# Two-layer graph network with layer norm, typed edges and GRU update

A Trainium2 kernel in Tile, and a series of changes to it. Each change is traced through the code, then its result is given.

`by_matrix` turns the sorted edge list into per-window fields, counts edge types and degrees, and normalises the node rows in chunks of seven blocks into `tab1`. It then makes one pass per entry of `FRONT`, 25 in all, and a last one that builds nothing. Each of the 25 builds a bf16 adjacency slab, and each pass after the first multiplies the previous slab with `tab1` in 105 accumulating matmuls, the wide pieces coming from three `wide1` slots. Slabs are stored to `adj_d` and read back over `BACK` for the second layer and the GRU, and `general` recomputes everything under `tc.If(bad)`. Tile supplies the semaphores and slots, `manual_schedule` holds the engines it lists to code order, and Python generators advanced by `run` decide how the stages interleave in that order.

## The inputs

The reference program's inputs, by name, type and shape:

~~~text
x: float32 [6250, 128]
src: int32 [206250]
dst: int32 [206250]
edge_type_9: int32 [206250]
L0_gnn_W: float32 [128, 128]
L0_gnn_b: float32 [128]
L1_gnn_W_msg: float32 [128, 128]
L1_gnn_b_msg: float32 [128]
L1_gnn_edge_embed: float32 [9, 128]
L1_gnn_W_ih: float32 [384, 128]
L1_gnn_W_hh: float32 [384, 128]
L1_gnn_b_ih: float32 [384]
L1_gnn_b_hh: float32 [384]
~~~

## The kernel

This version passes the check below. Parts that the changes do not touch are left out, as marked.

~~~python
import itertools
from contextlib import ExitStack
import concourse.bass as bass
import concourse.tile as tile
from concourse import mybir
from concourse.bass import ds
from concourse.masks import make_identity
from concourse._compat import with_exitstack
F32 = mybir.dt.float32
BF16 = mybir.dt.bfloat16
F32R = mybir.dt.float32r
I32 = mybir.dt.int32
I16 = mybir.dt.int16
AF = mybir.ActivationFunctionType
ALU = mybir.AluOpType
AX = mybir.AxisListType
PSUM = bass.MemoryType.PSUM
DRAM = bass.MemoryType.DRAM
P = 128
N = 6250
NB = 49
NP = NB * P
H = 128
TYPES = 9
E = 206250
GT = 16
NG = 101
NT = NG * GT
CB = 7
NCH = NB // CB
EPS = 1e-5
HALF = P // 2
WP = 125
WB = 25
ROWS = 3
GB = 4
NW = NP // 2
TW = 32
SPAN = 32
CODES = NB + 1
DC = 2 * P
FRONT = [(0, P)] + [(d, DC) for d in range(P, NP, DC)]
HP = 7
SPL = 3
LEVELS = 4
BY_ACT = (0, 2, 4, 6)
NARROW = 1
BACK = [(0, 3 * P)] + [(d, min(4 * P, NP - d)) for d in range(3 * P, NP, 4 * P)]
def spread(n, k):
    return [n * (i + 1) // k for i in range(k)]
def general(tc, bad_i, x, src, dst, etype, w0T, b0, wmsgT, b_msg, emb, wihT, whhT, b_ih, b_hh, out):
# ... lines 52 to 55 left out
    with tc.If(bad), ExitStack() as ctx:
        dram = ctx.enter_context(tc.tile_pool(name="g_dram", bufs=1, space=DRAM))
        one = ctx.enter_context(tc.tile_pool(name="g_one", bufs=1))
        psp = ctx.enter_context(tc.tile_pool(name="g_ps", bufs=1, space=PSUM))
        xg = dram.tile([NP, H], F32, name="xg")
        hg = dram.tile([NP, H], F32, name="hg")
        table = dram.tile([NP, H], F32, name="table_g")
        outg = dram.tile([NP, H], F32, name="outg")
        counts = dram.tile([NP, TYPES], F32, name="counts_g")
        ident = one.tile([P, P], F32, name="g_ident")
        make_identity(nc, ident)
        ones = one.tile([P, P], F32, name="g_ones")
        nc.vector.memset(ones, 1.0)
        eps = one.tile([P, 1], F32, name="g_eps")
        nc.vector.memset(eps, EPS)
        iota = one.tile([P, P], F32, name="g_iota")
        nc.gpsimd.iota(iota, pattern=[[1, P]], base=0, channel_multiplier=0,
                       allow_small_or_imprecise_dtypes=True)
        starts = one.tile([P, NB], F32, name="g_starts")
        nc.gpsimd.iota(starts, pattern=[[P, NB]], base=0, channel_multiplier=0,
                       allow_small_or_imprecise_dtypes=True)
        w0 = one.tile([P, H], F32, name="g_w0")
        wmsg = one.tile([P, H], F32, name="g_wmsg")
        wih = one.tile([P, 3 * H], F32, name="g_wih")
        whh = one.tile([P, 3 * H], F32, name="g_whh")
        rows_b = one.tile([1, 5 * H], F32, name="g_rows_b")
        bhh_row = one.tile([1, 2 * H], F32, name="g_bhh_row")
        emb_sb = one.tile([TYPES, H], F32, name="g_emb")
        bmsg_sb = one.tile([TYPES, H], F32, name="g_bmsg")
# ... lines 85 to 99 left out
        zero = one.tile([P, H], F32, name="g_zero")
# ... lines 101 to 103 left out
        deg = one.tile([P, NB], F32, name="g_deg")
        nc.vector.memset(deg, 0.0)
        low_i = one.tile([P, GT], I32, name="g_low_i")
        idx = one.tile([P, GT], I32, name="g_idx")
        to_i = one.tile([P, GT], I32, name="g_to_i")
        typ_i = one.tile([P, GT], I32, name="g_typ_i")
        val = one.tile([P, GT], F32, name="g_val")
        hot = one.tile([P, GT, P], F32, name="g_hot")
        hot_n = one.tile([P, GT, NB], F32, name="g_hot_n")
        def one_hot(to, values, n):
            nc.vector.tensor_tensor(
                to,
                values.unsqueeze(2).to_broadcast([P, GT, n]),
                iota[:, :n].unsqueeze(1).to_broadcast([P, GT, n]),
                ALU.is_equal,
            )
        with tc.For_i(0, NG) as g:
# ... lines 121 to 127 left out
            ps = psp.tile([P, NB], F32, name="g_deg_ps")
# ... lines 129 to 131 left out
        norm = one.tile([P, NB], F32, name="g_norm")
# ... lines 133 to 135 left out
        xb = one.tile([P, H], F32, name="g_xb")
        f = one.tile([P, H], F32, name="g_f")
        st = one.tile([P, 6], F32, name="g_st")
        mv = one.tile([P, 2], F32, name="g_mv")
        rstd = one.tile([P, 1], F32, name="g_rstd")
        def layernorm():
            nc.vector.bn_stats(st, xb)
            nc.vector.bn_aggr(mv, st)
            nc.scalar.activation(rstd, mv[:, 1:2], AF.Sqrt, bias=eps)
            nc.vector.reciprocal(rstd, rstd)
            nc.vector.tensor_scalar(f, xb, mv[:, 0:1], 0.0, op0=ALU.subtract, op1=ALU.max)
            nc.vector.tensor_scalar(f, f, rstd, None, op0=ALU.mult)
# ... lines 148 to 152 left out
        rows = one.tile([P, GT, H], F32, name="g_rows")
        acc = one.tile([P, P], F32, name="g_acc")
        tacc = one.tile([P, TYPES], F32, name="g_tacc")
        hot_t = one.tile([P, GT, TYPES], F32, name="g_hot_t")
        def sums_to(w, of, types):
# ... lines 158 to 160 left out
            with tc.For_i(0, NG) as g:
# ... lines 162 to 172 left out
                ps = psp.tile([P, P], F32, name="g_acc_ps")
# ... lines 174 to 176 left out
                if types:
# ... lines 178 to 180 left out
                    pt = psp.tile([P, TYPES], F32, name="g_typ_ps")
# ... lines 182 to 184 left out
        with tc.For_i(0, NB) as w:
# ... lines 186 to 188 left out
            ps = psp.tile([P, H], F32, name="g_l0_ps")
# ... lines 190 to 196 left out
        cnt = one.tile([P, TYPES], F32, name="g_cnt")
        cntT = one.tile([TYPES, P], F32, name="g_cntT")
        hT = one.tile([P, P], F32, name="g_hT")
        msg = one.tile([P, P], F32, name="g_msg")
        rz = one.tile([P, 2 * H], F32, name="g_rz")
        n = one.tile([P, H], F32, name="g_n")
        with tc.For_i(0, NB) as w:
# ... lines 204 to 207 left out
            pt = psp.tile([P, P], F32, name="g_turn")
            nc.tensor.transpose(pt[:TYPES, :], cnt, ident)
            nc.vector.tensor_copy(cntT, pt[:TYPES, :])
            pm = psp.tile([P, P], F32, name="g_msg_ps")
# ... lines 212 to 214 left out
            ph = psp.tile([P, P], F32, name="g_turn")
            nc.tensor.transpose(ph, f, ident)
            nc.vector.tensor_copy(hT, ph)
            pg = psp.tile([P, 4 * H], F32, name="g_gates")
# ... lines 219 to 251 left out
):
# ... lines 253 to 255 left out
    const = ctx.enter_context(tc.tile_pool(name="const", bufs=1))
    early = ctx.enter_context(ExitStack())
    dram = ctx.enter_context(tc.tile_pool(name="dram", bufs=1, space=DRAM))
    flat = dram.tile([NT + 1, 2 * 4 * HALF], I16, name="flat")
    types_d = dram.tile([SPL * TYPES, NP], BF16, name="types_d")
    adj_d = [dram.tile([P, NB, n], BF16, name=f"adj_d{c}") for c, (_, n) in enumerate(BACK)]
    ident = const.tile([P, P], F32, name="ident")
    make_identity(nc, ident)
    ident_b = const.tile([P, P], BF16, name="ident_b")
    nc.vector.tensor_copy(ident_b, ident)
    ones = const.tile([P, P], F32, name="ones")
    nc.vector.memset(ones, 1.0)
    eps = const.tile([P, 1], F32, name="eps")
    nc.vector.memset(eps, EPS)
    iota = const.tile([P, P + 1], BF16, name="iota")
    nc.gpsimd.iota(iota, pattern=[[1, P + 1]], base=0, channel_multiplier=0,
                   allow_small_or_imprecise_dtypes=True)
    iota_1 = const.tile([P, P], BF16, name="iota_1")
    nc.vector.tensor_copy(iota_1, iota[:, 1:])
    xs = const.tile([P, NB, H], F32, name="xs")
    rstd = const.tile([P, NB], F32, name="rstd")
    sh = const.tile([P, NB], F32, name="sh")
    b0_b = const.tile([P, H], F32, name="b0_b")
    w0_sb = const.tile([P, H], F32, name="w0_sb")
    bih = const.tile([P, 3], F32, name="bih")
    bhh = const.tile([P, 3], F32, name="bhh")
    brz = const.tile([P, 2], F32, name="brz")
    emb_s = const.tile([SPL * TYPES, H], BF16, name="emb_s")
    reach = const.tile([P, NB], F32, name="reach")
    leave = const.tile([P, NB, len(BACK)], F32, name="leave")
    once = early.enter_context(tc.tile_pool(name="once", bufs=1))
    lo_t = once.tile([P, NW, 2], BF16, name="lo_t")
    code_t = once.tile([P, NW, 2], BF16, name="code_t")
    for t in (lo_t, code_t):
        nc.vector.memset(t[:, WP * WB :, :], 0.0)
    hot = [early.enter_context(tc.tile_pool(name="hot_a", bufs=1))]
    turns = itertools.count()
    def one_hot(to, twice, of):
        n, m = to.shape[1:]
        nc.vector.tensor_tensor(
            to.rearrange("p j (k t) -> p j k t", t=2),
            twice.unsqueeze(2).to_broadcast([P, n, m // 2, 2]),
            of[:, :m].rearrange("p (k t) -> p k t", t=2).unsqueeze(1).to_broadcast([P, n, m // 2, 2]),
            ALU.is_equal,
        )
    def hots(w0, place=None):
        if place is None:
            pool = hot[next(turns) % 2]
            hot_l = pool.tile([P, TW, P], BF16, name="hot_l")
            hot_c = pool.tile([P, TW, CODES], BF16, name="hot_c")
        else:
            hot_l = place[:, : TW * P].rearrange("p (t n) -> p t n", n=P)
            hot_c = place[:, TW * P : TW * (P + CODES)].rearrange("p (t n) -> p t n", n=CODES)
        one_hot(hot_l, lo_t[:, w0 : w0 + TW, :], iota)
        one_hot(hot_c, code_t[:, w0 : w0 + TW, :], iota_1)
        return hot_l, hot_c
    def run(steps, n):
        for _ in range(n):
            if next(steps, "end") == "end":
                return
    work = early.enter_context(tc.tile_pool(name="work", bufs=2, reuse_waits="tile"))
    adj_odd = early.enter_context(tc.tile_pool(name="adj_odd", bufs=1, reuse_waits="tile"))
    first_place = adj_odd.tile([P, NB, DC], BF16, name="adj").rearrange("p n d -> p (n d)")
    adj_first = first_place[:, : NB * P].rearrange("p (n d) -> p n d", d=P)
    with tc.tile_pool(name="pro", bufs=1) as pro, tc.manual_schedule(
        engines={mybir.EngineType.PE, mybir.EngineType.Activation, mybir.EngineType.DVE}
    ):
        look = ExitStack()
        raw = look.enter_context(tc.tile_pool(name="raw", bufs=1, side="right"))
        pps = look.enter_context(tc.tile_pool(name="turn_ps", bufs=6, space=PSUM))
        dps = look.enter_context(tc.tile_pool(name="row_ps", bufs=1, space=PSUM))
        heads = pro.tile([NG, GT], I32, name="heads")
        dst_i = raw.tile([P, NT], I32, name="dst_i")
        src_i = raw.tile([P, NT], I32, name="src_i")
        typ_i = raw.tile([P, NT], I32, name="typ_i")
        nc.sync.dma_start(out=heads, in_=dst[0, :].rearrange("(g t) -> g t", t=GT))
        nc.sync.dma_start(out=dst_i, in_=dst)
        nc.scalar.dma_start(out=src_i, in_=src)
        nc.sync.dma_start(out=typ_i, in_=etype)
        nc.vector.memset(xs[:, full, :], 0.0)
        for c in range(NCH):
            lo, hi = c * CB, min((c + 1) * CB, full)
            nc.sync.dma_start(
                out=xs[:, lo:hi, :], in_=x[lo * P : hi * P, :].rearrange("(b p) f -> p b f", p=P)
            )
        nc.sync.dma_start(out=xs[:tail, full, :], in_=x[full * P : N, :])
        emb_bmsg = work.tile([P, DC // P, H], F32, name="y", bufs=1)
        emb_f, bmsg_f = emb_bmsg[:TYPES, 0, :], emb_bmsg[:TYPES, 1, :]
        starts = raw.tile([NG, P], F32, name="starts")
        nc.gpsimd.iota(starts, pattern=[[2 * WB, P]], base=0, channel_multiplier=0,
                       allow_small_or_imprecise_dtypes=True)
        nodes = pro.tile([P, WB], F32, name="nodes")
        nc.gpsimd.iota(nodes, pattern=[[2, WB]], base=0, channel_multiplier=2 * WB,
                       allow_small_or_imprecise_dtypes=True)
        one_b = pro.tile([P, 1], BF16, name="one_b")
        nc.vector.memset(one_b, 1.0)
        less = raw.tile([NG, GT, P], BF16, name="less")
# ... lines 353 to 358 left out
        base_ps = dps.tile([P, 1], F32, name="base_ps")
        for j in range(GT):
            nc.tensor.matmul(base_ps, less[:, j, :], one_b[:NG, :], start=(j == 0), stop=(j == GT - 1))
        dst_f = raw.tile([P, NT], F32, name="dst_f")
        nc.scalar.copy(dst_f, dst_i)
        low_i = raw.tile([P, NT], I32, name="low_i")
        nc.vector.tensor_scalar(low_i, src_i, P - 1, None, op0=ALU.bitwise_and)
        base = pro.tile([P, 1], F32, name="base")
        nc.vector.tensor_scalar(base, base_ps, 1.0, float(NT - SPAN + 1), op0=ALU.max, op1=ALU.min)
        nc.vector.tensor_scalar(base, base, -1.0, None, op0=ALU.add)
        base_i = pro.tile([P, 2], I32, name="base_i")
        for h in range(2):
            nc.vector.tensor_scalar(base_i[:, h : h + 1], base, float(h * HALF * NT), None, op0=ALU.add)
        span = pro.tile([P, 2, SPAN], I32, name="span")
        for h in range(2):
            nc.gpsimd.indirect_dma_start(
                out=span[:, h, :],
                out_offset=None,
                in_=dst.rearrange("p t -> (p t)").unsqueeze(1),
                in_offset=bass.IndirectOffsetOnAxis(ap=base_i[:, h : h + 1], axis=0),
            )
        nc.vector.tensor_scalar(base, base, 2.0, -1.0, op0=ALU.mult, op1=ALU.add)
        low_b = raw.tile([P, NT], BF16, name="low_b")
        nc.scalar.copy(low_b, low_i)
        nc.vector.tensor_scalar(src_i, src_i, 7, None, op0=ALU.logical_shift_right)
        code_b = raw.tile([P, NT], BF16, name="code_b")
        nc.scalar.copy(code_b, src_i)
        typ_b = raw.tile([P, NT], BF16, name="typ_b")
        nc.vector.tensor_scalar(typ_b, typ_i, 0.0, float(TYPES - 1), op0=ALU.max, op1=ALU.min)
        row_i = pro.tile([P, WB], I32, name="row_i")
        nc.vector.memset(row_i, 0.0)
        pick = raw.tile([WB, 2 * WP - WB], F32, name="pick")
        nc.gpsimd.memset(pick, 0.0)
        nc.gpsimd.tensor_copy(pick[:, WP - WB : WP], ident[:WB, :WB])
        is_less = raw.tile([P, WB, 2 * SPAN], BF16, name="is_less")
        row = pro.tile([P, WB], F32, name="row")
        def search():
            nc.vector.tensor_tensor(
                is_less,
                span.rearrange("p h t -> p (h t)").unsqueeze(1).to_broadcast([P, WB, 2 * SPAN]),
                nodes.unsqueeze(2).to_broadcast([P, WB, 2 * SPAN]),
                ALU.is_lt,
            )
        def search_sums():
            nc.vector.tensor_reduce(row, is_less, AX.X, ALU.add)
            nc.vector.tensor_scalar(row, row, base, 0.0, op0=ALU.add, op1=ALU.max)
            nc.vector.tensor_scalar(row, row, float(4 * HALF), None, op0=ALU.mult)
        st = pro.tile([P, NB, 6], F32, name="st")
        stats_left = iter(range(NB))
        def stats(n):
            for b in itertools.islice(stats_left, n):
                nc.vector.bn_stats(st[:, b, :], xs[:, b, :])
        def last_of_search():
            split = WP // WB
            row_ps = dps.tile([P, P], F32, name="row_ps")
            nc.tensor.transpose(row_ps[:WB, :], row, ident)
            row_t = raw.tile([WB, P], F32, name="row_t")
            nc.vector.tensor_copy(row_t, row_ps[:WB, :])
            stats(11)
            row2_ps = dps.tile([P, P], F32, name="row_ps")
            for r in range(split):
# ... lines 420 to 427 left out
        turned = raw.tile([P, NT // P + 1, 2, 4, HALF], I16, name="turned")
        for k0 in range(0, NT // P + 1, 4):
            k1 = min(k0 + 4, NT // P + 1)
            n = min(P, NT - k0 * P)
            for i, given in ((0, dst_f), (3, low_b), (2, typ_b), (1, code_b)):
                ps = pps.tile([P, 4, P], F32, name="turn")
                for k in range(k0, k1):
                    n = min(P, NT - k * P)
                    cols = slice(k * P, k * P + n)
                    nc.tensor.matmul(
                        ps[:n, k - k0, :],
                        given[:, cols],
                        ident if given is dst_f else ident_b,
                        start=True,
                        stop=True,
                    )
                to = turned[:n, k0:k1, :, i, :]
                halves = ps[:n, : k1 - k0, :].rearrange("p k (h j) -> p k h j", h=2)
                if i in (1, 2):
                    nc.vector.tensor_scalar(to, halves, 1.0, None, op0=ALU.add)
                else:
                    nc.scalar.copy(to, halves)
            if k0 == 0:
                search()
                stats(4)
            if k0 == 4:
                search_sums()
            if n == P:
                nc.sync.dma_start(
                    out=flat[k0 * P : k1 * P, :].rearrange("(k p) e -> p k e", p=P),
                    in_=turned[:, k0:k1].rearrange("p k h f e -> p k (h f e)"),
                )
            else:
                nc.sync.dma_start(out=flat[k0 * P : NT, :], in_=turned[:n, k0].rearrange("p h f e -> p (h f e)"))
        last_of_search()
        far = raw.tile([1, 4 * P], I16, name="far")
        nc.gpsimd.memset(far, -2.0)
        nc.sync.dma_start(out=flat[NT : NT + 1, :], in_=far)
        look.close()
        tab1_p = early.enter_context(tc.tile_pool(name="tab1_p", bufs=1, side="right"))
        tab1 = [
            tab1_p.tile([P, SPL, CB, H], BF16, name=f"tab1_{q}")
            if q < NARROW
            else tab1_p.tile([P, 2, CB, H], F32R, name=f"tab1_{q}")
            for q in range(NCH)
        ]
        look = ExitStack()
        wnd = look.enter_context(tc.tile_pool(name="wnd", bufs=2))
        pps = look.enter_context(tc.tile_pool(name="turn_ps", bufs=5, space=PSUM))
        tps = look.enter_context(tc.tile_pool(name="sums_ps", bufs=2, space=PSUM))
        dps = look.enter_context(tc.tile_pool(name="deg_ps", bufs=1, space=PSUM))
# ... lines 479 to 485 left out
        mine = [pro.tile([P, WB * ROWS, 2], I16, name=f"mine{d}") for d in range(2)]
        for d in range(2):
            nc.gpsimd.iota(mine[d].rearrange("p (b r) t -> p b r t", r=ROWS),
                           pattern=[[2 * WP, WB], [0, ROWS], [0, 2]], base=d, channel_multiplier=2,
                           allow_small_or_imprecise_dtypes=True)
        rows3 = SPL * TYPES
        both = 32 + rows3
        first_level = TYPES - LEVELS
        levels = pro.tile([P, LEVELS], F32, name="levels")
# ... lines 495 to 497 left out
        sel = pro.tile([P, TYPES, both], BF16, name="sel")
        nc.gpsimd.memset(sel, 0.0)
        top = pro.tile([1, both], BF16, name="top")
# ... lines 501 to 510 left out
        ones_b = pro.tile([TYPES, GB * WP], BF16, name="ones_b")
        nc.gpsimd.memset(ones_b, 1.0)
        counts_p = look.enter_context(tc.tile_pool(name="counts_p", bufs=1, side="right"))
        counts = counts_p.tile([rows3, NW, 2], BF16, name="counts")
        nc.gpsimd.memset(counts[:, WP * WB :, :], 0.0)
        stats(NB)
        mean = once.tile([P, NB], F32, name="mean")
        apart = pro.tile([P, NB], F32, name="apart")
        dev = once.tile([P, NB], F32, name="dev")
# ... lines 520 to 527 left out
        terms = pro.tile([TYPES, SPL, H], BF16, name="terms")
# ... lines 529 to 538 left out
        def fetch(b0_, nb):
            got_of[b0_] = wnd.tile([P, GB, ROWS, 4, HALF], I16, name="got")
            for b in range(nb):
                nc.gpsimd.indirect_dma_start(
                    out=got_of[b0_][:, b].rearrange("p r f j -> p (r f j)"),
                    out_offset=None,
                    in_=edges_flat,
                    in_offset=bass.IndirectOffsetOnAxis(ap=row_i[:, b0_ + b : b0_ + b + 1], axis=0),
                )
        def inside_of(b0_, nb):
            n = nb * ROWS
            g = got_of.pop(b0_)[:, :nb].rearrange("p b r f j -> p (b r) f j")
            inside = wnd.tile([P, 2, GB * ROWS, HALF], BF16, name="inside", bufs=1)
            for d in range(2):
# ... lines 553 to 557 left out
                )
            yield
            fields = wnd.tile([P, GB * ROWS, 3, 2, HALF], BF16, name="fields")
            for d in range(2):
# ... lines 562 to 567 left out
            turns_ = {i: pps.tile([P, 4, P], F32, name="turn") for i in (1, 0, 2)}
            for i in (1, 0, 2):
                for b in range(nb):
                    for r in range(ROWS):
# ... lines 572 to 577 left out
                        )
            yield
            w0_ = b0_ * WP
            typ_of[b0_] = wnd.tile([P, GB * WP], BF16, name="typ")
            for i in (1, 0, 2):
                if i == 0:
                    yield
                ws = turns_[i][:, :nb, :WP]
                if i == 1:
                    nc.scalar.copy(typ_of[b0_][:, : nb * WP].rearrange("j (b p) -> j b p", p=WP), ws)
                else:
                    to = (code_t, None, lo_t)[i][:, w0_ : w0_ + nb * WP, :]
                    nc.scalar.copy(
                        to.rearrange("j (b p) t -> j b p t", p=WP), ws.unsqueeze(3).to_broadcast([P, nb, WP, 2])
                    )
        def count(b0_, nb):
            n = nb * WP
            typ = typ_of.pop(b0_)[:, :n]
            sums_t = tps.tile([P, 512], F32, name="sums")
            masks = []
            for k in range(first_level, TYPES):
                m = wnd.tile([P, GB * WP], BF16, name="m_act", bufs=4)
                nc.scalar.activation(m[:, :n], typ, AF.Sign, bias=levels[:, k - first_level : k - first_level + 1])
                masks.append((k, m))
            yield
            for k in range(first_level):
                m = wnd.tile([P, GB * WP], BF16, name="m_dve", bufs=6)
                nc.vector.tensor_scalar(m[:, :n], typ, float(1 + k), None, op0=ALU.is_equal)
                masks.append((k, m))
            yield
            for i, (k, m) in enumerate(masks):
                nc.tensor.matmul(sums_t[:both, :n], sel[:, k, :], m[:, :n], start=(i == 0), stop=False)
            nc.tensor.matmul(sums_t[:both, :n], top, ones_b[:1, :n], start=False, stop=True)
            yield
            for d in (0, 1):
                nc.scalar.copy(counts[:, b0_ * WP : b0_ * WP + n, d], sums_t[32 * d : 32 * d + rows3, :n])
        deg_of = {}
        def degrees(c):
            deg_of[c] = dps.tile([P, CB], F32, name="deg")
            for k in range(CB):
                w = (c * CB + k) * P // 2
                nc.tensor.matmul(
                    deg_of[c][:, k : k + 1],
                    counts[:TYPES, w : w + P // 2, :].rearrange("t w d -> t (w d)"),
                    ones_b[:, :1],
                    start=True,
                    stop=True,
                )
        def scales(c):
            blocks = slice(c * CB, (c + 1) * CB)
            deg = deg_of.pop(c)
            nc.vector.scalar_tensor_tensor(
                scale[:, blocks], deg, 1.0, dev[:, blocks], op0=ALU.max, op1=ALU.mult
            )
            nc.vector.tensor_copy(reach[:, blocks], deg)
        def root(c):
            blocks = slice(c * CB, (c + 1) * CB)
            nc.scalar.activation(scale[:, blocks], scale[:, blocks], AF.Sqrt)
        def shifts(c):
            blocks = slice(c * CB, (c + 1) * CB)
            nc.vector.reciprocal(scale[:, blocks], scale[:, blocks])
            nc.vector.scalar_tensor_tensor(
                shift_[:, blocks], mean[:, blocks], -0.5, scale[:, blocks], op0=ALU.mult, op1=ALU.mult
            )
        scale = once.tile([P, NB], F32, name="scale")
        shift_ = once.tile([P, NB], F32, name="shift_")
        f_of = {}
        def rows_of(c, mine_, others):
            if c < NCH - 2:
                f_of[c] = wnd.tile([P, CB, H], F32, name="f1", bufs=1)
            else:
                place = wnd.tile([P, GB * ROWS, 3, 2, HALF], BF16, name="fields")
                place = place.rearrange("p a f d j -> p (a f d j)")[:, : 2 * CB * H]
                f_of[c] = place.bitcast(F32).rearrange("p (b f) -> p b f", f=H)
            for k in range(CB):
                b = c * CB + k
                to, of, by, add = f_of[c][:, k, :], xs[:, b, :], scale[:, b : b + 1], shift_[:, b : b + 1]
                if k in others:
                    nc.scalar.activation(to, of, AF.Identity, bias=add, scale=by)
                elif k in mine_:
                    nc.vector.tensor_scalar(to, of, by, add, op0=ALU.mult, op1=ALU.add)
        def terms_of(c):
            f, tab = f_of.pop(c), tab1[c]
            nc.vector.tensor_scalar(tab[:, 0], f, 0.0, None, op0=ALU.max)
            if c < NARROW:
                nc.vector.scalar_tensor_tensor(f, f, 0.0, tab[:, 0], op0=ALU.max, op1=ALU.subtract)
                nc.vector.tensor_copy(tab[:, 1], f)
                nc.vector.tensor_tensor(tab[:, 2], f, tab[:, 1], ALU.subtract)
            else:
                nc.vector.scalar_tensor_tensor(
                    tab[:, 1], f, 0.0, tab[:, 0].bitcast(F32), op0=ALU.max, op1=ALU.subtract
                )
        ACT_ROWS = 3
        fetch(*groups[0])
        for i in range(len(groups)):
            if i + 1 < len(groups):
                fetch(*groups[i + 1])
            new = inside_of(*groups[i])
            old = count(*groups[i - 1]) if i >= 1 else iter(())
            c = i - 3
            run(old, 1)
            run(new, 1)
            if c >= 0:
                degrees(c)
                scales(c)
                root(c)
            run(new, 1)
            run(old, 1)
            run(new, 1)
            if c >= 0:
                shifts(c)
                rows_of(c, range(ACT_ROWS, CB), range(ACT_ROWS))
            run(new, 1)
            run(old, 2)
            if c >= 0:
                terms_of(c)
        assert len(groups) == NCH
        old = count(*groups[NCH - 1])
        run(old, 1)
        degrees(NCH - 3)
        scales(NCH - 3)
        root(NCH - 3)
        degrees(NCH - 2)
        run(old, 1)
        shifts(NCH - 3)
        scales(NCH - 2)
        root(NCH - 2)
        rows_of(NCH - 3, (), range(CB))
        run(old, 2)
        early_hots = [hots(0)]
        shifts(NCH - 2)
        rows_of(NCH - 2, (), range(CB))
        degrees(NCH - 1)
        scales(NCH - 1)
        root(NCH - 1)
        early_hots.append(hots(TW, first_place[:, NB * P :]))
        shifts(NCH - 1)
        rows_of(NCH - 1, (), range(CB))
        for c in (NCH - 3, NCH - 2, NCH - 1):
            terms_of(c)
        nc.sync.dma_start(out=types_d, in_=counts.rearrange("p w d -> p (w d)"))
        look.close()
    accp = ctx.enter_context(tc.tile_pool(name="acc_ps", bufs=2, space=PSUM, reuse_waits="tile"))
    def sums(nd, tables, pieces_of):
        acc = accp.tile([P, 512], F32, name="acc")
        twice = nd == P
        def steps():
            for q, tab in enumerate(tables):
                a = pieces_of(q)
                for i in range(HP):
                    for s in range(tab.shape[1]):
                        nc.tensor.matmul(
                            acc[:, : 2 * P].rearrange("f (t n) -> f t n", t=2) if twice else acc[:, :nd],
                            tab[:, s, i, :],
                            a[:, i, :P].unsqueeze(1).to_broadcast([P, 2, P]) if twice else a[:, i, :nd],
                            start=(q == 0 and i == 0 and s == 0),
                            stop=(q == len(tables) - 1 and i == HP - 1 and s == tab.shape[1] - 1),
                        )
                        yield
        return acc, steps()
    hot.append(early.enter_context(tc.tile_pool(name="hot_b", bufs=1)))
    with tc.tile_pool(name="adj_even", bufs=1, reuse_waits="tile") as adj_even, tc.tile_pool(
        name="wide1", bufs=3, reuse_waits="tile"
    ) as wide1p, tc.tile_pool(
        name="ev_ps", bufs=3, space=PSUM, reuse_waits="tile"
    ) as evp, tc.manual_schedule(
        engines={mybir.EngineType.PE, mybir.EngineType.Activation, mybir.EngineType.DVE}
    ):
        def build(adj, batch, parts):
            hot_l, hot_c = batch
            made = []
            for part in parts:
                ps = evp.tile([P, 2, 512], F32, name="ev")
# ... lines 751 to 767 left out
        def first_layer(c, acc):
# ... lines 769 to 771 left out
            r = work.tile([P, DC], F32, name="rl", bufs=1)
# ... lines 773 to 775 left out
            for k in range(nb):
                nc.tensor.matmul(ps[:, k, :], r[:, k * P : (k + 1) * P], w0_sb, start=True, stop=True)
            yield
            x2 = xs[:, blocks, :]
            y = work.tile([P, DC // P, H], F32, name="y", bufs=1)
            nc.vector.tensor_tensor(y[:, :nb], ps[:, :nb], b0_b.unsqueeze(1).to_broadcast([P, nb, H]), ALU.add)
            nc.vector.tensor_add(x2, x2, y[:, :nb])
            yield
            st = work.tile([P, DC // P, 6], F32, name="st2")
            mv = work.tile([P, DC // P, 2], F32, name="mv2", bufs=3)
            for k in range(nb):
                nc.vector.bn_stats(st[:, k, :], x2[:, k, :])
                nc.vector.bn_aggr(mv[:, k, :], st[:, k, :])
            yield
            nc.scalar.activation(rstd[:, blocks], mv[:, :nb, 1], AF.Sqrt, bias=eps)
            nc.vector.reciprocal(rstd[:, blocks], rstd[:, blocks])
# ... lines 792 to 794 left out
        RUN = 32
        cast_at = {0: (1, 2), 2: (3,), 3: (4,), 4: (5,), 5: (6,)}
        TOTAL = (NARROW * SPL + (NCH - NARROW) * 2) * HP
        ROUNDS = DC // RUN
# ... lines 799 to 801 left out
        adjs = {}
        before, late = None, iter(())
        NC = len(FRONT)
        for c in range(NC + 1):
            d0, nd = FRONT[c] if c < NC else (NP, 0)
            acc, steps = None, iter(())
            wide = {}
            if c > 0:
                done = adjs.pop(c - 1)
                n = FRONT[c - 1][1]
                acc, steps = sums(
                    n, tab1, lambda q, done=done, wide=wide: wide[q] if q >= NARROW else done[:, q * HP : (q + 1) * HP]
                )
            if c < NC:
                adjs[c] = (adj_even if c % 2 else adj_odd).tile([P, NB, DC], BF16, name="adj") if c > 0 else adj_first
            rounds = nd // RUN if c < NC else ROUNDS
            ends = spread(TOTAL, rounds)
            def cast(q):
                wide[q] = wide1p.tile([P, HP, DC], F32R, name="wide1")
                make = nc.scalar.copy if (q - NARROW) % 2 == 0 else nc.vector.tensor_copy
                make(wide[q][:, :, :n], done[:, q * HP : (q + 1) * HP, :n])
            for r in range(rounds):
                casts = cast_at.get(r, ()) if c > 0 else ()
                for q in casts:
                    if r == 0:
                        cast(q)
                if c < NC:
# ... lines 829 to 838 left out
                for q in casts:
                    if r > 0:
                        cast(q)
                if before is not None and r in (0, 2, 3, 6):
                    run(before, 1)
                if r == 2:
                    run(late, 1)
                run(steps, ends[r] - (ends[r - 1] if r else 0))
            run(steps, TOTAL)
            late = before if before is not None else iter(())
            before = first_layer(c - 1, acc) if acc is not None else None
            if c < NC:
                for to, (b0_, n_) in zip(adj_d, BACK):
                    lo, hi = max(b0_, d0), min(b0_ + n_, d0 + nd)
                    if lo < hi:
                        nc.sync.dma_start(out=to[:, :, lo - b0_ : hi - b0_], in_=adjs[c][:, :, lo - d0 : hi - d0])
        run(late, 1)
        run(before, 5)
    early.close()
    early_p = tc.tile_pool(name="tab2a", bufs=1, reuse_waits="tile")
    with early_p as tab2a, tc.tile_pool(name="gru_a", bufs=2, reuse_waits="tile") as gru_a, tc.tile_pool(
        name="tab2b", bufs=1, reuse_waits="tile"
    ) as tab2b, tc.tile_pool(name="f2_p", bufs=2, reuse_waits="tile") as f2p, tc.tile_pool(
        name="back", bufs=4, reuse_waits="tile"
    ) as backp, tc.tile_pool(name="gru", bufs=2, reuse_waits="tile") as gru, tc.tile_pool(name="wide", bufs=3, side="right", reuse_waits="tile") as wide, tc.tile_pool(
        name="gate_ps", bufs=1, space=PSUM
    ) as gps:
        ident_r = gru_a.tile([P, P], F32R, name="ident_r", bufs=1)
        wmsg_sb = gru_a.tile([P, H], F32, name="wmsg_sb", bufs=1)
        wih_sb = gru_a.tile([P, 3 * H], F32, name="wih_sb", bufs=1)
        whh_sb = gru_a.tile([P, 3 * H], F32, name="whh_sb", bufs=1)
        tab2 = [
            (tab2a if c < NCH - 2 else tab2b).tile([P, 2, CB, H], F32R, name=f"tab2_{c}") for c in range(NCH)
        ]
        for c in range(NCH):
            f = f2p.tile([P, CB, H], F32, name="f2")
# ... lines 875 to 883 left out
        def second_layer(d0, nd, acc):
            nb = nd // P
            b0_ = d0 // P
            types = gru_a.tile([SPL * TYPES, 512], BF16, name="types")
            nc.sync.dma_start(out=types[:, :nd], in_=types_d[:, d0 : d0 + nd])
            sum_sb = gru_a.tile([P, 512], F32, name="sum_sb")
            nc.scalar.copy(sum_sb[:, :nd], acc[:, :nd])
            hT_ps = gps.tile([P, 512], F32, name="tr")
# ... lines 892 to 900 left out
            hT = gru_a.tile([P, 512], F32, name="hT")
            nc.vector.tensor_copy(hT[:, :nd], hT_ps[:, :nd])
            yield
            msg_ps = gps.tile([P, 512], F32, name="msg_ps")
            nc.tensor.matmul(msg_ps[:, :nd], wmsg_sb, sum_sb[:, :nd], start=True, stop=False)
            nc.tensor.matmul(msg_ps[:, :nd], emb_s, types[:, :nd], start=False, stop=True)
            msg = gru.tile([P, 512], F32, name="msg")
            nc.scalar.copy(msg[:, :nd], msg_ps[:, :nd])
            yield
            gates = [gps.tile([P, 512], F32, name=f"gate{g}") for g in range(4)]
# ... lines 911 to 918 left out
            r = gru.tile([P, 512], F32, name="rg")
            z = gru.tile([P, 512], F32, name="zg")
            nc.scalar.activation(r[:, :nd], gates[0][:, :nd], AF.Sigmoid, bias=brz[:, 0:1])
            nc.scalar.activation(z[:, :nd], gates[1][:, :nd], AF.Sigmoid, bias=brz[:, 1:2])
            n = gru.tile([P, 512], F32, name="ng")
# ... lines 924 to 928 left out
            o = gru.tile([P, 512], F32, name="og")
# ... lines 930 to 933 left out
            o_ps = gps.tile([P, 512], F32, name="tr")
            for k in range(nb):
                nc.tensor.transpose(o_ps[:, k * P : (k + 1) * P], o[:, k * P : (k + 1) * P], ident)
            res = gru.tile([P, 4, H], F32, name="res")
# ... lines 938 to 948 left out
        def row_sums(q, c, piece):
            nc.vector.tensor_reduce(leave[:, q * HP : (q + 1) * HP, c], piece, AX.X, ALU.add)
        stages = 6
        before = None
        for c, (d0, nd) in enumerate(BACK):
            pieces = {}
            if 0 <= c - 2 < NB // HP:
                again = backp.tile([P, HP, 512], BF16, name="piece")
# ... lines 957 to 959 left out
            def block(q, c=c, nd=nd, pieces=pieces):
                if q not in pieces:
                    piece = backp.tile([P, HP, 512], BF16, name="piece")
                    nc.sync.dma_start(out=piece[:, :, :nd], in_=adj_d[c][:, q * HP : (q + 1) * HP, :])
                    pieces[q] = wide.tile([P, HP, 512], F32R, name="wide")
# ... lines 965 to 984 left out
        out_n = gru_a.tile([P, NB], F32, name="out_n", bufs=1)
        nc.vector.tensor_reduce(out_n, leave, AX.X, ALU.add)
        nc.vector.tensor_tensor(out_n, out_n, reach, ALU.not_equal)
        odd = gru_a.tile([P, 2], F32, name="odd", bufs=1)
# ... lines 989 to 991 left out
        odd_ps = gps.tile([P, 512], F32, name="msg_ps")
# ... lines 993 to 997 left out
def gnn_kernel(tc, *args):
    with tc.tile_pool(name="bad", bufs=1) as pool:
        bad_i = pool.tile([P, 1], I32, name="bad_i")
        by_matrix(tc, bad_i, *args)
        general(tc, bad_i, *args)
def kernel(**inputs):
# ... lines 1004 to 1007 left out
    def edges(name, fill):
        a = _np.asarray(inputs[name])
        a = _np.pad(a, (0, NT * P - E), constant_values=fill)
        return _np.ascontiguousarray(a.reshape(NT, P).T)
    def turned(name):
        return _np.ascontiguousarray(_np.asarray(inputs[name]).T)
    def same(name):
        return _np.ascontiguousarray(inputs[name])
# ... lines 1016 to 1032 left out
    for name, a in given.items():
        arrays[f"in_{name}_dram"] = a
        args.append(nc.dram_tensor(f"in_{name}_dram", a.shape, mybir.dt.from_np(a.dtype), kind="ExternalInput").ap())
    args.append(nc.dram_tensor("out_0_dram", (N, H), F32, kind="ExternalOutput").ap())
# ... lines 1037 to 1041 left out
~~~

## The check

Each version is built for the chip and then run in the instruction-level simulator with its race detector on. The run must end, and the outputs must be finite and agree with the reference within bounds. A version can fail by a data race (a PSUM bank conflict among them), a semaphore race, a deadlock, NaN or inf, wrong values, a read of memory that it has not written, or a refusal by the build. The simulator fills memory that was never written with NaN and refuses most reads of bytes that still belong to an earlier tile. Tile gives a tile its slot at its first write; tiles of one tag take their slots in the order in which the code first writes them, while other ready work may be reordered; a deadlock over slots is found when the kernel is built.

## Change 1, to the kernel above

~~~diff
--- before.py
+++ after.py
@@ -815,7 +815,8 @@
             if c < NC:
                 adjs[c] = (adj_even if c % 2 else adj_odd).tile([P, NB, DC], BF16, name="adj") if c > 0 else adj_first
             rounds = nd // RUN if c < NC else ROUNDS
-            ends = spread(TOTAL, rounds)
+            lead = (NARROW * SPL + 2) * HP if c == 1 else 0
+            ends = spread(TOTAL - lead, rounds) if c != 1 else [0, *spread(TOTAL - lead, rounds - 1)]
             def cast(q):
                 wide[q] = wide1p.tile([P, HP, DC], F32R, name="wide1")
                 make = nc.scalar.copy if (q - NARROW) % 2 == 0 else nc.vector.tensor_copy
@@ -825,6 +826,8 @@
                 for q in casts:
                     if r == 0:
                         cast(q)
+                if r == 0:
+                    run(steps, lead)
                 if c < NC:
                     at = d0 + r * RUN
                     per = 2 * TW // RUN
~~~

For `c == 1`, the change issues the first `lead` accumulation steps in round 0, after the round's casts and ahead of the remaining round work, and spreads the rest over the later rounds. Two things are to be checked: whether each `wide[q]` is cast before the step that reads it, and whether each reused `wide1` slot's earlier readers are issued ahead of the cast that claims it.

`tab1[0]` has SPL = 3 planes and the other six tables have two, so with HP = 7 a pass has 21 + 6·14 = 105 steps. Table q = 0 takes steps 1–21, q = 1 takes 22–35, q = 2 takes 36–49, q = 3 takes 50–63, q = 4 takes 64–77, q = 5 takes 78–91 and q = 6 takes 92–105. `lead` is (3 + 2)·7 = 35 and `ends` is [0, 10, ..., 70], so rounds 0 to 7 end at 35, 45, 55, 65, 75, 85, 95 and 105. `cast(1)` and `cast(2)` stand above `run(steps, lead)`. Tables 3, 4, 5 and 6 are cast in rounds 2, 3, 4 and 5, and are first read in rounds 2, 3, 5 and 6, where the casts stand above the closing `run`. Every cast precedes its reader.

`wide1p` has three slots, so `cast(4)`, `cast(5)` and `cast(6)` take those of 1, 2 and 3. By then 55, 65 and 75 steps are issued, and the old readers ended at 35, 49 and 63. For any other `c`, `lead` is 0 and that `run` issues nothing.

Verdict: it passes the check.

Result: the version passed the check.

## Change 2, to the kernel above

~~~diff
--- before.py
+++ after.py
@@ -317,9 +317,7 @@
     adj_odd = early.enter_context(tc.tile_pool(name="adj_odd", bufs=1, reuse_waits="tile"))
     first_place = adj_odd.tile([P, NB, DC], BF16, name="adj").rearrange("p n d -> p (n d)")
     adj_first = first_place[:, : NB * P].rearrange("p (n d) -> p n d", d=P)
-    with tc.tile_pool(name="pro", bufs=1) as pro, tc.manual_schedule(
-        engines={mybir.EngineType.PE, mybir.EngineType.Activation, mybir.EngineType.DVE}
-    ):
+    with tc.tile_pool(name="pro", bufs=1) as pro, tc.manual_schedule(engines={mybir.EngineType.DVE}):
         look = ExitStack()
         raw = look.enter_context(tc.tile_pool(name="raw", bufs=1, side="right"))
         pps = look.enter_context(tc.tile_pool(name="turn_ps", bufs=6, space=PSUM))
@@ -359,10 +357,6 @@
         base_ps = dps.tile([P, 1], F32, name="base_ps")
         for j in range(GT):
             nc.tensor.matmul(base_ps, less[:, j, :], one_b[:NG, :], start=(j == 0), stop=(j == GT - 1))
-        dst_f = raw.tile([P, NT], F32, name="dst_f")
-        nc.scalar.copy(dst_f, dst_i)
-        low_i = raw.tile([P, NT], I32, name="low_i")
-        nc.vector.tensor_scalar(low_i, src_i, P - 1, None, op0=ALU.bitwise_and)
         base = pro.tile([P, 1], F32, name="base")
         nc.vector.tensor_scalar(base, base_ps, 1.0, float(NT - SPAN + 1), op0=ALU.max, op1=ALU.min)
         nc.vector.tensor_scalar(base, base, -1.0, None, op0=ALU.add)
@@ -378,6 +372,10 @@
                 in_offset=bass.IndirectOffsetOnAxis(ap=base_i[:, h : h + 1], axis=0),
             )
         nc.vector.tensor_scalar(base, base, 2.0, -1.0, op0=ALU.mult, op1=ALU.add)
+        dst_f = raw.tile([P, NT], F32, name="dst_f")
+        nc.scalar.copy(dst_f, dst_i)
+        low_i = raw.tile([P, NT], I32, name="low_i")
+        nc.vector.tensor_scalar(low_i, src_i, P - 1, None, op0=ALU.bitwise_and)
         low_b = raw.tile([P, NT], BF16, name="low_b")
         nc.scalar.copy(low_b, low_i)
         nc.vector.tensor_scalar(src_i, src_i, 7, None, op0=ALU.logical_shift_right)
~~~

The change limits the prologue's `manual_schedule` to DVE and moves the writes of `dst_f` and `low_i` below the `span` gathers. Two things are to be checked: whether the pools' slots can always be released with DVE in code order while PE and Activation may be reordered, and whether `low_i` reads `src_i` before the in-place shift.

In the first scope each `turn` tile is filled and copied out before the next is begun, and `row_t` copies the first `row_ps` before the second is allocated. In the second scope a group fills three of five `turn` slots and empties them in the same iteration. The two `got` and two `typ` slots are last read one iteration before their reuse, four `m_act` and five `m_dve` masks fit four and six slots, `scales(c)` reads the only `deg` slot ahead of the next `degrees`, and `terms_of` ends `f1` before the next `rows_of` writes it. The kernel above passes with all three engines held to this order of slots, and the moved lines write fresh tiles, so every wait, for data, a slot or DVE's turn, points to an earlier line. The earliest unscheduled instruction can always go, and PE or Activation work pulled forward cannot take a slot out of turn, since first writes of one tag keep code order.

`low_i` and the in-place `nc.vector.tensor_scalar(src_i, src_i, 7, None, op0=ALU.logical_shift_right)` are both on DVE, which stays in code order, and `low_i` still stands above. The `code_b` copy on Activation depends on the shift's result, so it cannot be moved ahead of it.

Verdict: it passes the check.

Result: the version passed the check.

## Change 3, to the kernel above

~~~diff
--- before.py
+++ after.py
@@ -382,7 +382,7 @@
         nc.scalar.copy(low_b, low_i)
         nc.vector.tensor_scalar(src_i, src_i, 7, None, op0=ALU.logical_shift_right)
         code_b = raw.tile([P, NT], BF16, name="code_b")
-        nc.scalar.copy(code_b, src_i)
+        nc.vector.tensor_copy(code_b, src_i)
         typ_b = raw.tile([P, NT], BF16, name="typ_b")
         nc.vector.tensor_scalar(typ_b, typ_i, 0.0, float(TYPES - 1), op0=ALU.max, op1=ALU.min)
         row_i = pro.tile([P, WB], I32, name="row_i")
@@ -429,7 +429,7 @@
         for k0 in range(0, NT // P + 1, 4):
             k1 = min(k0 + 4, NT // P + 1)
             n = min(P, NT - k0 * P)
-            for i, given in ((0, dst_f), (3, low_b), (2, typ_b), (1, code_b)):
+            for i, given in enumerate((dst_f, code_b, typ_b, low_b)):
                 ps = pps.tile([P, 4, P], F32, name="turn")
                 for k in range(k0, k1):
                     n = min(P, NT - k * P)
@@ -448,9 +448,10 @@
                 else:
                     nc.scalar.copy(to, halves)
             if k0 == 0:
+                stats(8)
+            if k0 == 4:
                 search()
-                stats(4)
-            if k0 == 4:
+            if k0 == 8:
                 search_sums()
             if n == P:
                 nc.sync.dma_start(
~~~

The change moves the `code_b` copy to the vector engine, transposes the four fields in index order, and issues `search` and `search_sums` one group of `k0` later. Two things are to be checked: whether `row` is complete before `last_of_search` reads it, and whether each field's `turn` tile still lands in its own index of `turned` with the right offset.

NT // P is 12, so `k0` takes 0, 4, 8 and 12, and both new conditions are met. `search()` writes `is_less` at `k0 == 4`. `search_sums()` at `k0 == 8` reduces it into `row`, adds `base` and scales by 4·HALF. All of these are DVE instructions in code order, and `base` received its last update before the loop. `last_of_search()` is called after the group of `k0 == 12`, and its transpose on PE waits for the last write of `row`. `stats` draws from one iterator, so eight blocks, then eleven, then `stats(NB)` cover all 49 blocks once each.

`enumerate((dst_f, code_b, typ_b, low_b))` pairs 0 with `dst_f`, 1 with `code_b`, 2 with `typ_b` and 3 with `low_b`, the same pairs as the explicit list. The destination `turned[:n, k0:k1, :, i, :]` and the test `i in (1, 2)` follow `i`, so code and type get the added 1.0 and the other two a plain copy. Each `turn` tile is emptied before the next is begun, within six slots. `code_b` now follows the shift of `src_i` on the same engine.

Verdict: it passes the check.

Result: the version passed the check.

## Change 4, on top of change 3

~~~diff
--- before.py
+++ after.py
@@ -382,7 +382,7 @@
         nc.scalar.copy(low_b, low_i)
         nc.vector.tensor_scalar(src_i, src_i, 7, None, op0=ALU.logical_shift_right)
         code_b = raw.tile([P, NT], BF16, name="code_b")
-        nc.vector.tensor_copy(code_b, src_i)
+        nc.scalar.copy(code_b, src_i)
         typ_b = raw.tile([P, NT], BF16, name="typ_b")
         nc.vector.tensor_scalar(typ_b, typ_i, 0.0, float(TYPES - 1), op0=ALU.max, op1=ALU.min)
         row_i = pro.tile([P, WB], I32, name="row_i")
~~~

The change returns the `code_b` copy from the vector engine to the scalar engine, keeping the index-ordered transposes and later search. Two things are to be checked: whether the copy of `code_b` reads `src_i` only after its in-place shift, and whether Activation's fixed order places that copy ahead of every `turned` evacuation that depends on it.

`src_i` is touched in this order: its load, the read that makes `low_i`, the in-place `logical_shift_right` by 7, and the copy into `code_b`. The first two computations are on DVE and the copy is on Activation, so Tile makes the copy wait for the shift, a write to the same tile. No printed line below writes `src_i` again, so the copy takes the shifted codes and nothing overwrites them under it.

Activation meets the copies of `dst_f`, `low_b` and `code_b` above the loop, and inside it only the evacuations for `i` = 0 and 3. The `code_b` copy needs the shift alone, and every DVE instruction up to the shift stands above that copy, so none of them waits on an evacuation. PE takes `code_b` for the second `turn` tile of a group. It waits for the copy, and the copy waits for no PE instruction below it; the `base_ps` matmuls, which DVE meets ahead of the shift, stand above. The evacuation for `i` = 1 is a DVE `tensor_scalar` standing below all of these. All waits run toward earlier lines, and the code empties each `turn` tile before it begins the next, within six slots.

Verdict: it passes the check.

Result: the version passed the check.

## Change 5, on top of change 1

~~~diff
--- before.py
+++ after.py
@@ -378,11 +378,15 @@
                 in_offset=bass.IndirectOffsetOnAxis(ap=base_i[:, h : h + 1], axis=0),
             )
         nc.vector.tensor_scalar(base, base, 2.0, -1.0, op0=ALU.mult, op1=ALU.add)
+        dst_f = raw.tile([P, NT], F32, name="dst_f")
+        nc.scalar.copy(dst_f, dst_i)
+        low_i = raw.tile([P, NT], I32, name="low_i")
+        nc.vector.tensor_scalar(low_i, src_i, P - 1, None, op0=ALU.bitwise_and)
         low_b = raw.tile([P, NT], BF16, name="low_b")
         nc.scalar.copy(low_b, low_i)
         nc.vector.tensor_scalar(src_i, src_i, 7, None, op0=ALU.logical_shift_right)
         code_b = raw.tile([P, NT], BF16, name="code_b")
-        nc.scalar.copy(code_b, src_i)
+        nc.vector.tensor_copy(code_b, src_i)
         typ_b = raw.tile([P, NT], BF16, name="typ_b")
         nc.vector.tensor_scalar(typ_b, typ_i, 0.0, float(TYPES - 1), op0=ALU.max, op1=ALU.min)
         row_i = pro.tile([P, WB], I32, name="row_i")
~~~

The change adds a second allocation and write of `dst_f` and `low_i` after the gathers, leaving the earlier ones in place, and moves the `code_b` copy to the vector engine. Two things are to be checked: whether the second `dst_f` and `low_i` can take the single slots held by the first, and whether `low_i` and `code_b` read `src_i` on the correct sides of its shift.

`raw` has `bufs=1`, so both tiles named `dst_f` share one slot, as do both named `low_i`. Between the first and second allocations stand only the `base`, `base_i` and `span` lines, and none of them reads `dst_f` or `low_i`. Each first tile therefore has one access, its own write, and is released when that write finishes. The second `dst_f` is written on Activation and the second `low_i` on DVE, the engines that wrote the first ones, so each wait is for an instruction already ahead in the same queue. From there the Python names mean the second tiles: `low_b`, the transposes and the test `given is dst_f` all use those, and no read of reclaimed bytes remains.

Both `low_i` writes mask `src_i` with P - 1 and stand above the in-place shift by 7. `code_b` is copied below the shift. All four are DVE instructions, which this scope holds to code order, so the masks see the full index and the copy sees the shifted code. `low_b` reads `low_i`, a separate tile that the shift does not touch.

Verdict: it passes the check.

Result: the version passed the check.

## Change 6, to the kernel above

~~~diff
--- before.py
+++ after.py
@@ -694,12 +694,9 @@
         assert len(groups) == NCH
         old = count(*groups[NCH - 1])
         run(old, 1)
-        degrees(NCH - 3)
-        scales(NCH - 3)
-        root(NCH - 3)
+        shifts(NCH - 3)
         degrees(NCH - 2)
         run(old, 1)
-        shifts(NCH - 3)
         scales(NCH - 2)
         root(NCH - 2)
         rows_of(NCH - 3, (), range(CB))
~~~

After the group loop, the change removes `degrees`, `scales` and `root` for chunk `NCH - 3` and moves that chunk's `shifts` ahead of `degrees(NCH - 2)`. Two things are to be checked: whether `scale` holds the rooted values of chunk `NCH - 3` when `shifts(NCH - 3)` reads them, and whether `reach` is written for every block before the final comparison.

`assert len(groups) == NCH` fixes seven groups, so `i` runs from 0 to 6 and `c = i - 3` reaches 3 at most. The loop thus calls `degrees`, `scales` and `root` for chunks 0 to 3 only. NCH - 3 is chunk 4, whose blocks are columns 28 to 34 of `scale`, and the three removed lines were the only calls that served it. The first write of any column of `scale` is the `scalar_tensor_tensor` in `scales`. `root` and `shifts` update its columns in place.

After the loop `shifts(NCH - 3)` now opens with `nc.vector.reciprocal(scale[:, blocks], scale[:, blocks])` over columns 28 to 34. DVE keeps code order, and no instruction before or after has put a value there, so the reciprocal reads bytes of `scale` that were never written.

`reach[:, 28:35]` is also left unwritten, since `scales` copies the degrees into it. Seven blocks of rows would be normalised with a scale that was never computed.

Verdict: it reads memory that it has not written, or goes out of bounds.

Result: the version read memory that it had not written, or went out of bounds.

~~~text
RuntimeError: Attempt to read data for sbuf tensor scale_467 (id: 70) accessed memory that's uninitialized
~~~

## Change 7, to the kernel above

~~~diff
--- before.py
+++ after.py
@@ -580,8 +580,6 @@
             w0_ = b0_ * WP
             typ_of[b0_] = wnd.tile([P, GB * WP], BF16, name="typ")
             for i in (1, 0, 2):
-                if i == 0:
-                    yield
                 ws = turns_[i][:, :nb, :WP]
                 if i == 1:
                     nc.scalar.copy(typ_of[b0_][:, : nb * WP].rearrange("j (b p) -> j b p", p=WP), ws)
~~~

The change removes the `yield` between the `typ_of` copy and the `code_t` and `lo_t` copies in `inside_of`, so one step issues all three. Two things are to be checked: whether the loop's `run(new, 1)` calls still exhaust every `inside_of` generator, and whether the new order of Activation copies lets the `turn` and `typ` slots be released without a circular wait.

`inside_of` is left with two yields, one after `inside` and one after the transposes, so it has three segments. The loop calls `run(new, 1)` four times per iteration. The first makes `inside`, the second fills `fields` and the three `turn` tiles, and the third issues all three copies and ends the generator. The fourth call receives `"end"` from `next(steps, "end")` and returns. Each generator is exhausted inside its own iteration, before the next iteration's `count` pops `typ_of`.

A group writes three `turn` tiles in the order 1, 0, 2 and Activation empties them in that order. There are five slots, so the next group has two free and takes a third from a tile whose copy was issued an iteration earlier. `typ` has two slots: the tile of group i reuses that of group i - 2, whose reads on Activation and DVE belong to `count` in iteration i - 1. The `code_t` and `lo_t` copies now precede the Activation part of `rows_of`. They need only the transposes of the second segment, and those need nothing from `rows_of`. Every wait points to an earlier line, so no circle closes.

Verdict: it passes the check.

Result: the version passed the check.

## Change 8, on top of change 5

~~~diff
--- before.py
+++ after.py
@@ -819,8 +819,7 @@
             if c < NC:
                 adjs[c] = (adj_even if c % 2 else adj_odd).tile([P, NB, DC], BF16, name="adj") if c > 0 else adj_first
             rounds = nd // RUN if c < NC else ROUNDS
-            lead = (NARROW * SPL + 2) * HP if c == 1 else 0
-            ends = spread(TOTAL - lead, rounds) if c != 1 else [0, *spread(TOTAL - lead, rounds - 1)]
+            ends = spread(TOTAL, rounds)
             def cast(q):
                 wide[q] = wide1p.tile([P, HP, DC], F32R, name="wide1")
                 make = nc.scalar.copy if (q - NARROW) % 2 == 0 else nc.vector.tensor_copy
@@ -830,8 +829,6 @@
                 for q in casts:
                     if r == 0:
                         cast(q)
-                if r == 0:
-                    run(steps, lead)
                 if c < NC:
                     at = d0 + r * RUN
                     per = 2 * TW // RUN
~~~

The change removes `lead` and the early batch of accumulation steps for `c == 1`, so every pass spreads `TOTAL` steps evenly over its rounds. Two things are to be checked: whether each `wide[q]` is cast before the first step that reads it under the even spread, and whether steps holding a `wide1` slot precede the cast that reuses it.

`ends` is `spread(105, 8)` in every pass with `c > 0`: 13, 26, 39, 52, 65, 78, 91 and 105. Table 0 fills steps 1–21 and reads `done` directly, and tables 1 to 6 begin at steps 22, 36, 50, 64, 78 and 92. Tables 1 and 2 are cast in round 0 and first read in rounds 1 and 2. Tables 3, 4 and 5 are cast in rounds 2, 3 and 4 and first read in rounds 3, 4 and 5. Table 6 is cast in round 5 and first read in round 7. Each entry of `wide` exists when `pieces_of(q)` asks for it.

Three `wide1` slots serve six casts. `cast(4)` in round 3 takes the slot of table 1, whose last step is 35, with 39 issued. `cast(5)` in round 4 takes that of table 2, ended at 49, with 52 issued. `cast(6)` in round 5 takes that of table 3, ended at 63, with 65 issued. The next pass's first three casts take the slots of tables 4, 5 and 6, whose steps are all issued by `run(steps, TOTAL)`. Pass 0 has no casts and an empty `steps`.

Verdict: it passes the check.

Result: the version passed the check.
